# A change to a kernel

A Trainium2 kernel in Tile for eight cores. Each change is traced through the code before it is run; then its result is given, and at the end why.

## The inputs

From the reference program:

~~~python
kernel_name = 'mk_xattn_ffn_d2_seqx_r4_dc2b4e'
~~~

The reference program's inputs, by name, type and shape, before any split over the cores:

~~~text
x: bfloat16 [8, 256, 256]
ctx_1024: bfloat16 [8, 256, 256]
L0_xattn_Wq: bfloat16 [256, 256]
L0_xattn_bq: bfloat16 [256]
L0_xattn_Wk: bfloat16 [256, 256]
L0_xattn_bk: bfloat16 [256]
L0_xattn_Wv: bfloat16 [256, 256]
L0_xattn_bv: bfloat16 [256]
L0_xattn_Wo: bfloat16 [256, 256]
L0_xattn_bo: bfloat16 [256]
L0_ffn_router_weight: bfloat16 [8, 256]
L0_ffn_w1: bfloat16 [8, 512, 256]
L0_ffn_w2: bfloat16 [8, 256, 256]
L1_xattn_Wq: bfloat16 [256, 256]
L1_xattn_bq: bfloat16 [256]
L1_xattn_Wk: bfloat16 [256, 256]
L1_xattn_bk: bfloat16 [256]
L1_xattn_Wv: bfloat16 [256, 256]
L1_xattn_bv: bfloat16 [256]
L1_ffn_router_w: bfloat16 [8, 256]
L1_ffn_actor_w1: bfloat16 [50, 256]
L1_ffn_actor_b1: bfloat16 [50]
L1_ffn_actor_w2: bfloat16 [6, 50]
L1_ffn_actor_b2: bfloat16 [6]
L1_ffn_gate_w: bfloat16 [8, 672, 256]
L1_ffn_up_w: bfloat16 [8, 672, 256]
L1_ffn_down_w: bfloat16 [8, 256, 672]
~~~

## The kernel

This version passes the check below. Lines that stand in the diff are not repeated here, as marked.

~~~python
import concourse.bass as bass
from concourse import mybir
from concourse.masks import make_identity
BF = mybir.dt.bfloat16
H16 = mybir.dt.float16
F = mybir.dt.float32
A = mybir.ActivationFunctionType
AX = mybir.AxisListType
OP = mybir.AluOpType
EPS = 1e-5
RG = [list(range(8))]
def input_shard_spec():
    b = ("core_a", "core_b", "hbm")
    return {"x": (b, None, None), "ctx_1024": (b, None, None)}
def kernel(tc, ins, outs):
    nc = tc.nc
    from contextlib import ExitStack
# ... lines 18 to 34 stand in the diff
            eng.dma_start(out=t[:], in_=full(key).rearrange("(k p) n -> p k n", p=128))
            W[key] = t
        def loadrow(key, n, eng):
# ... lines 38 to 98 stand in the diff
        nc.vector.tensor_copy(identb[:], ident[:])
# ... lines 100 to 129 stand in the diff
                    for k in range(2):
                        nc.tensor.matmul(o, KW[l][:, k, 4 * g:4 * g + 4, :].rearrange("p h d -> p (h d)"), ctxT[:, k, :], start=(k == 0), stop=False)
                    nc.tensor.matmul(o, KB[l][:, 4 * g:4 * g + 4, :].rearrange("p h d -> p (h d)"), ones[0:1, :], start=False, stop=True)
                nc.scalar.activation(kt[:, 2 * gp:2 * gp + 2, :].rearrange("p g s -> p (g s)"), pt[:], A.Copy, scale=0.25)
# ... lines 134 to 140 stand in the diff
                    nc.tensor.matmul(o, ctxT[:, k, kb * 128:(kb + 1) * 128], W[f"L{l}_xattn_Wv"][:, k, :], start=(k == 0), stop=False)
# ... lines 142 to 214 stand in the diff
            nc.vector.reciprocal(rc[:], ov[:, :, 16])
            rcb = rc[:].unsqueeze(2).to_broadcast([128, 16, 16])
            xo = wk.tile([128, 256], F, name=f"xo{t}")
# ... lines 218 to 229 stand in the diff
                nc.vector.tensor_tensor(out=xo[:], in0=po[:, 0:256], in1=src, op=OP.add)
            else:
                cx = wk.tile([128, 256], F, name="cxf")
# ... lines 233 to 242 stand in the diff
            for k in range(2):
                nc.tensor.transpose(pt[:, 64 + 64 * k:64 + 64 * k + 50], aw1n[:, k * 128:(k + 1) * 128], identb[0:50, 0:50])
            nc.tensor.transpose(pt[0:50, 256:262], aw2n[:], identb[0:6, 0:6])
            r = cst.tile([128, 4, 8], BF, name="rT")
            nc.vector.tensor_copy(r[:].rearrange("p a b -> p (a b)"), pt[:, 0:32])
            rT.append(r)
            a1 = cst.tile([128, 2, 50], BF, name="a1T")
            nc.vector.tensor_copy(a1[:], pt[:, 64:192].rearrange("p (k a) -> p k a", k=2)[:, :, 0:50])
# ... lines 251 to 304 stand in the diff
                nc.vector.max_index(mi[:], mx[:], al[:])
                kf = wk.tile([128, 1], F, name="kf")
# ... lines 307 to 431 stand in the diff
            inc = cc.remote_dma_broadcast_einops(every[:], mf, remote_sem=recv, repeat="R p f -> S p R f")
            cc.wait_inc(recv, inc, acquire=[every[:]])
        o = outs[0][:, :, :].rearrange("r (t p) h -> p r t h", p=128)
        ev = every[:].rearrange("p r (t h) -> p r t h", t=2)
        for t in range(2):
            (nc.sync if t == 0 else nc.scalar).dma_start(out=o[:, :, t, :], in_=ev[:, :, t, :])
~~~

## The check

Each version is built for the chip and then run in the instruction-level simulator with its race detector on. The run must end, and the outputs must be finite and agree with the reference within bounds. A version can fail by a data race, a semaphore race, a deadlock, NaN or inf, wrong values, a read of memory that it has not written, or a refusal by the build. The simulator fills memory that was never written with NaN and refuses most reads of bytes that still belong to an earlier tile. Tile gives a tile its slot at its first write; tiles of one tag take their slots in the order in which the code first writes them, while other ready work may be reordered; a deadlock over slots is found when the kernel is built.

## Change 1, to the kernel above

~~~diff
--- before.py
+++ after.py
@@ -18,17 +18,15 @@
     with ExitStack() as es:
         cst = es.enter_context(tc.sbuf_pool(name="cst", bufs=1))
         wk = es.enter_context(tc.sbuf_pool(name="wk", bufs=2))
-        wk3 = es.enter_context(tc.sbuf_pool(name="wk3", bufs=4))
-        pp = es.enter_context(tc.psum_pool(name="pp", bufs=8))
-        def ps(name, dt=F):
-            return pp.tile([128, 512 if dt == F else 1024], dt, tag="ps", name=name)
+        wk4 = es.enter_context(tc.sbuf_pool(name="wk4", bufs=6))
+        pst = es.enter_context(tc.psum_pool(name="pst", bufs=2))
+        pgu = es.enter_context(tc.psum_pool(name="pgu", bufs=4))
+        pmi = es.enter_context(tc.psum_pool(name="pmi", bufs=2))
+        def bank(pool, name, dt=F):
+            return pool.tile([128, 512 if dt == F else 1024], dt, tag="b", name=name)
         def full(name):
             ap = ins[name]
             return ap[tuple(slice(None) for _ in ap.shape)]
-        xb = cst.tile([128, 2, 256], BF, name="xb")
-        nc.sync.dma_start(out=xb[:], in_=full("x").rearrange("o (t p) h -> p (o t) h", p=128))
-        ctxT = cst.tile([128, 2, 256], BF, name="ctxT")
-        nc.sync.dma_start_transpose(out=ctxT[:], in_=full("ctx_1024").rearrange("o s h -> (o s) h"))
         W = {}
         def loadw(key, eng):
             t = cst.tile([128, 2, 256], BF, name=key)
@@ -38,61 +36,36 @@
             t = cst.tile([1, n], BF, name=key)
             eng.dma_start(out=t[:], in_=full(key).unsqueeze(0))
             W[key] = t
+        ctxT = cst.tile([128, 2, 256], BF, name="ctxT")
+        nc.sync.dma_start_transpose(out=ctxT[:], in_=full("ctx_1024").rearrange("o s h -> (o s) h"))
+        xb = cst.tile([128, 2, 256], BF, name="xb")
+        nc.scalar.dma_start(out=xb[:], in_=full("x").rearrange("o (t p) h -> p (o t) h", p=128))
         loadw("L0_xattn_Wk", nc.scalar)
         loadw("L0_xattn_Wq", nc.scalar)
-        loadrow("L0_xattn_bk", 256, nc.scalar)
-        loadrow("L0_xattn_bq", 256, nc.scalar)
-        loadw("L0_xattn_Wv", nc.sync)
-        loadrow("L0_xattn_bv", 256, nc.sync)
-        loadw("L0_xattn_Wo", nc.sync)
-        loadrow("L0_xattn_bo", 256, nc.sync)
-        rwn = cst.tile([8, 2, 256], BF, name="rwn")
-        nc.sync.dma_start(out=rwn[:, 0, :], in_=full("L0_ffn_router_weight"))
-        nc.sync.dma_start(out=rwn[:, 1, :], in_=full("L1_ffn_router_w"))
-        aw1n = cst.tile([50, 256], BF, name="aw1n")
-        nc.sync.dma_start(out=aw1n[:], in_=full("L1_ffn_actor_w1"))
-        aw2n = cst.tile([6, 50], BF, name="aw2n")
-        nc.sync.dma_start(out=aw2n[:], in_=full("L1_ffn_actor_w2"))
-        w1T, w2T = [], []
+        loadrow("L0_xattn_bk", 256, nc.gpsimd)
+        loadrow("L0_xattn_bq", 256, nc.gpsimd)
+        loadw("L0_xattn_Wv", nc.scalar)
+        loadrow("L0_xattn_bv", 256, nc.gpsimd)
+        loadw("L0_xattn_Wo", nc.scalar)
+        loadrow("L0_xattn_bo", 256, nc.gpsimd)
+        w1T, w2T, gT, uT, dT = [], [], [], [], []
         w1f = full("L0_ffn_w1").rearrange("e i h -> (e i) h")
         w2f = full("L0_ffn_w2").rearrange("e h i -> (e h) i")
-        def ldw1(c):
-            t = cst.tile([128, 2, 1024], BF, name=f"w1T{c}")
-            nc.sync.dma_start_transpose(out=t[:], in_=w1f[c * 1024:(c + 1) * 1024, :])
-            w1T.append(t)
-        def ldw2(c):
-            t = cst.tile([128, 2, 1024], BF, name=f"w2T{c}")
-            nc.sync.dma_start_transpose(out=t[:], in_=w2f[c * 1024:(c + 1) * 1024, :])
-            w2T.append(t)
-        ldw1(0)
-        ldw1(1)
-        ldw2(0)
-        for k in ("Wk", "Wv", "Wq"):
-            loadw("L1_xattn_" + k, nc.sync)
-        for k in ("bk", "bv", "bq"):
-            loadrow("L1_xattn_" + k, 256, nc.sync)
-        loadrow("L1_ffn_actor_b1", 50, nc.sync)
-        loadrow("L1_ffn_actor_b2", 6, nc.sync)
-        ldw1(2)
-        ldw1(3)
-        ldw2(1)
         gf = full("L1_ffn_gate_w").rearrange("e i h -> (e i) h")
         uf = full("L1_ffn_up_w").rearrange("e i h -> (e i) h")
         df = full("L1_ffn_down_w").rearrange("e h i -> (e h) i")
-        gT, uT, dT = [], [], []
+        def ldT(lst, name, shape, src):
+            t = cst.tile(shape, BF, name=f"{name}{len(lst)}")
+            nc.sync.dma_start_transpose(out=t[:], in_=src)
+            lst.append(t)
         for c in range(4):
-            t = cst.tile([128, 2, 1344], BF, name=f"gT{c}")
-            nc.sync.dma_start_transpose(out=t[:], in_=gf[c * 1344:(c + 1) * 1344, :])
-            gT.append(t)
-            t = cst.tile([128, 2, 1344], BF, name=f"uT{c}")
-            nc.sync.dma_start_transpose(out=t[:], in_=uf[c * 1344:(c + 1) * 1344, :])
-            uT.append(t)
-            t = cst.tile([128, 5, 512], BF, name=f"dT{c}")
-            nc.sync.dma_start_transpose(out=t[:], in_=df[c * 512:(c + 1) * 512, 0:640])
-            dT.append(t)
-        dn = cst.tile([128, 2, 8, 32], BF, name="dn")
-        for b in range(2):
-            nc.sync.dma_start(out=dn[:, b], in_=df[:, 640:672].rearrange("(e b p) i -> b p e i", b=2, p=128)[b])
+            ldT(w1T, "w1T", [128, 2, 1024], w1f[c * 1024:(c + 1) * 1024, :])
+            if c % 2 == 0:
+                ldT(w2T, "w2T", [128, 2, 1024], w2f[c * 512:c * 512 + 1024, :])
+        for c in range(4):
+            ldT(gT, "gT", [128, 2, 1344], gf[c * 1344:(c + 1) * 1344, :])
+            ldT(uT, "uT", [128, 2, 1344], uf[c * 1344:(c + 1) * 1344, :])
+            ldT(dT, "dT", [128, 5, 512], df[c * 512:(c + 1) * 512, 0:640])
         ident = cst.tile([128, 128], H16, name="ident")
         make_identity(nc, ident[:])
         identb = cst.tile([128, 128], BF, name="identb")
@@ -100,30 +73,35 @@
         ones = cst.tile([1, 256], BF, name="ones")
         nc.vector.memset(ones[:], 1.0)
         tri = cst.tile([128, 8, 8], F, name="tri")
-        nc.gpsimd.memset(tri[:], 0.0)
-        for e in range(1, 8):
-            nc.gpsimd.memset(tri[:, e, 0:e], 1.0)
+        econ = cst.tile([128, 8], F, name="econ")
         mhalf = cst.tile([128, 1], F, name="mhalf")
+        shift = cst.tile([128, 1], F, name="shift")
         nc.vector.memset(mhalf[:], -0.5)
+        nc.vector.memset(shift[:], -3.0)
+        rwn = cst.tile([8, 2, 256], BF, name="rwn")
+        aw1n = cst.tile([50, 256], BF, name="aw1n")
+        aw2n = cst.tile([6, 50], BF, name="aw2n")
+        dn = cst.tile([128, 2, 8, 32], BF, name="dn")
         QW, KW, QB, KB, KT, VA = {}, {}, {}, {}, {}, {}
+        for l, eng in ((0, nc.vector), (1, nc.gpsimd)):
+            for nm, dst, dstb in (("k", KW, KB), ("q", QW, QB)):
+                dst[l] = cst.tile([128, 2, 16, 32], BF, name=f"W{nm}P{l}")
+                dstb[l] = cst.tile([1, 16, 32], BF, name=f"b{nm}P{l}")
+                if l == 0:
+                    eng.memset(dst[l][:], 0.0)
+                    eng.memset(dstb[l][:], 0.0)
         def prep_pads(l, eng):
             p = f"L{l}_xattn_"
-            for nm, dst in (("k", KW), ("q", QW)):
-                t = cst.tile([128, 2, 16, 32], BF, name=f"W{nm}P{l}")
-                eng.memset(t[:], 0.0)
-                eng.tensor_copy(t[:, :, :, 0:16], W[p + "W" + nm][:].rearrange("p k (h d) -> p k h d", d=16))
-                dst[l] = t
-            for nm, dst in (("k", KB), ("q", QB)):
-                t = cst.tile([1, 16, 32], BF, name=f"b{nm}P{l}")
-                eng.memset(t[:], 0.0)
-                eng.tensor_copy(t[:, :, 0:16], W[p + "b" + nm][:].rearrange("p (h d) -> p h d", d=16))
-                if nm == "k":
-                    eng.memset(t[:, :, 16:17], 4.0)
-                dst[l] = t
+            for nm, dst, dstb in (("k", KW, KB), ("q", QW, QB)):
+                if l == 1:
+                    eng.memset(dst[l][:], 0.0)
+                    eng.memset(dstb[l][:], 0.0)
+                eng.tensor_copy(dst[l][:, :, :, 0:16], W[p + "W" + nm][:].rearrange("p k (h d) -> p k h d", d=16))
+                eng.tensor_copy(dstb[l][:, :, 0:16], W[p + "b" + nm][:].rearrange("p (h d) -> p h d", d=16))
         def prep_kv(l):
             kt = cst.tile([128, 4, 256], H16, name=f"KT{l}")
             for gp in range(2):
-                pt = ps("kps")
+                pt = bank(pgu, "kps")
                 for gi in range(2):
                     g = gp * 2 + gi
                     o = pt[:, gi * 256:(gi + 1) * 256]
@@ -134,7 +112,7 @@
             KT[l] = kt
             va = cst.tile([128, 2, 16, 17], H16, name=f"VA{l}")
             nc.gpsimd.memset(va[:, :, :, 16:17], 1.0)
-            pt = ps("vps")
+            pt = bank(pgu, "vps")
             for kb in range(2):
                 o = pt[:, kb * 256:(kb + 1) * 256]
                 for k in range(2):
@@ -142,73 +120,56 @@
                 nc.tensor.matmul(o, ones[0:1, 0:128], W[f"L{l}_xattn_bv"][:], start=False, stop=True)
             nc.vector.tensor_copy(va[:, :, :, 0:16], pt[:].rearrange("p (k h d) -> p k h d", k=2, d=16))
             VA[l] = va
-        negm = []
-        for i in range(4):
-            t = cst.tile([128, 16, 32], H16, name=f"negm{i}")
-            nc.gpsimd.memset(t[:], 0.0)
-            negm.append(t)
         def layernorm_T(src, tag):
             st = wk.tile([128, 6], F, name="st")
             mv = wk.tile([128, 2], F, name="mv")
-            rs = wk.tile([128, 1], F, name="rs")
             nc.vector.bn_stats(st[:], src)
             nc.vector.bn_aggr(mv[:], st[:])
-            nc.gpsimd.tensor_scalar(out=rs[:], in0=mv[:, 1:2], scalar1=EPS, scalar2=None, op0=OP.add)
             rstd = wk.tile([128, 1], F, name="rstd")
-            nc.gpsimd.tensor_tensor(out=rstd[:], in0=rs[:], in1=mhalf[:], op=OP.pow)
+            nc.gpsimd.tensor_scalar(out=rstd[:], in0=mv[:, 1:2], scalar1=EPS, scalar2=-0.5, op0=OP.add, op1=OP.pow)
             xn = wk.tile([128, 256], H16, name="xn")
             nc.vector.tensor_scalar(out=xn[:], in0=src, scalar1=mv[:, 0:1], scalar2=rstd[:], op0=OP.subtract, op1=OP.mult)
-            pt = ps("xTps", H16)
+            pt = bank(pmi, "xTps", H16)
             for k in range(2):
                 nc.tensor.transpose(pt[:, k * 128:(k + 1) * 128], xn[:, k * 128:(k + 1) * 128], ident[:])
             hT = wk.tile([128, 2, 128], H16, name="hT" + tag)
             nc.scalar.activation(hT[:].rearrange("p k t -> p (k t)"), pt[:, 0:256], A.Copy)
             return hT
+        lastexp = [None]
         def attention(l, t, src):
             hT = layernorm_T(src, "a")
-            nm = negm[2 * l + t]
-            qps = ps("qps")
-            for g in range(4):
-                o = qps[:, g * 128:(g + 1) * 128]
-                for k in range(2):
-                    nc.tensor.matmul(o, QW[l][:, k, 4 * g:4 * g + 4, :].rearrange("p h d -> p (h d)"), hT[:, k, :], start=(g == 0 and k == 0), stop=False, skip_group_check=True)
-                nc.tensor.matmul(o, QB[l][:, 4 * g:4 * g + 4, :].rearrange("p h d -> p (h d)"), ones[0:1, 0:128], start=False, stop=False, skip_group_check=True)
+            qps = bank(pmi, "qps")
             q1 = wk.tile([128, 4, 128], H16, name="q1")
-            nc.scalar.activation(q1[:].rearrange("p g t -> p (g t)"), qps[:], A.Copy)
-            q2 = wk.tile([128, 4, 128], H16, name="q2")
-            E = wk.tile([128, 2, 4, 2, 2, 128], H16, name="E")
             for gp in range(2):
-                sb = [ps(f"s{j}") for j in range(4)]
                 for gi in range(2):
                     g = 2 * gp + gi
-                    for j in range(4):
-                        r = slice(32 * j, 32 * j + 32)
-                        nc.tensor.matmul(sb[j][:, gi * 256:(gi + 1) * 256], q1[r, g, :], KT[l][r, g, :], start=True, stop=True)
-                for j in range(4):
-                    h0 = 8 * gp + j
-                    nc.vector.tensor_reduce(out=nm[:, h0:h0 + 5:4, 16], in_=sb[j][:].rearrange("p (g s) -> p g s", g=2), axis=AX.X, op=OP.max, negate=True)
-                for gi in range(2):
-                    g = 2 * gp + gi
-                    nc.tensor.matmul(qps[:, g * 128:(g + 1) * 128], nm[:, 4 * g:4 * g + 4, :].rearrange("p h d -> p (h d)"), ident[:], start=False, stop=True, skip_group_check=True)
-                nc.scalar.activation(q2[:, 2 * gp:2 * gp + 2, :].rearrange("p g t -> p (g t)"), qps[:, gp * 256:(gp + 1) * 256], A.Copy)
-            ops = ps("ops")
+                    o = qps[:, g * 128:(g + 1) * 128]
+                    for k in range(2):
+                        nc.tensor.matmul(o, QW[l][:, k, 4 * g:4 * g + 4, :].rearrange("p h d -> p (h d)"), hT[:, k, :], start=(k == 0), stop=False)
+                    nc.tensor.matmul(o, QB[l][:, 4 * g:4 * g + 4, :].rearrange("p h d -> p (h d)"), ones[0:1, 0:128], start=False, stop=True)
+            nc.scalar.activation(q1[:].rearrange("p g t -> p (g t)"), qps[:], A.Copy)
+            ops = bank(pmi, "ops")
             first = True
             for gp in range(2):
-                sb = [ps(f"st{j}") for j in range(4)]
-                for kb in range(2):
-                    for gi in range(2):
-                        g = 2 * gp + gi
-                        for j in range(4):
-                            r = slice(32 * j, 32 * j + 32)
+                for j in range(4):
+                    r = slice(32 * j, 32 * j + 32)
+                    sb = bank(pst, "st")
+                    E = wk4.tile([128, 2, 2, 128], H16 if l == 0 else BF, name=f"E{l}")
+                    for kb in range(2):
+                        for gi in range(2):
+                            g = 2 * gp + gi
                             c = (kb * 2 + gi) * 128
-                            nc.tensor.matmul(sb[j][:, c:c + 128], KT[l][r, g, kb * 128:(kb + 1) * 128], q2[r, g, :], start=True, stop=True)
-                for j in range(4):
-                    nc.scalar.activation(E[:, gp, j].rearrange("p a b c -> p (a b c)"), sb[j][:], A.Exp)
-                for j in range(4):
+                            nc.tensor.matmul(sb[:, c:c + 128], KT[l][r, g, kb * 128:(kb + 1) * 128], q1[r, g, :], start=True, stop=True)
+                    ef = E[:].rearrange("p a b c -> p (a b c)")
+                    if l == 0:
+                        ei = nc.scalar.activation(ef, sb[:], A.Exp, bias=shift[:])
+                    else:
+                        ei = nc.scalar.activation(ef, sb[:], A.Exp)
+                    lastexp[0] = ei
                     for gi in range(2):
                         h = 8 * gp + 4 * gi + j
                         for kb in range(2):
-                            nc.tensor.matmul(ops[:, h * 17:h * 17 + 17], E[:, gp, j, kb, gi, :], VA[l][:, kb, h, :], start=first, stop=(kb == 1), skip_group_check=True)
+                            nc.tensor.matmul(ops[:, h * 17:h * 17 + 17], E[:, kb, gi, :], VA[l][:, kb, h, :], start=first, stop=(kb == 1), skip_group_check=True)
                             first = False
             ov = ops[:, 0:272].rearrange("p (h d) -> p h d", d=17)
             rc = wk.tile([128, 16], F, name="rc")
@@ -218,12 +179,12 @@
             if l == 0:
                 cx = wk.tile([128, 256], H16, name="cx")
                 nc.vector.tensor_tensor(out=cx[:].rearrange("p (h d) -> p h d", d=16), in0=ov[:, :, 0:16], in1=rcb, op=OP.mult)
-                pt = ps("cTps", H16)
+                pt = bank(pmi, "cTps", H16)
                 for k in range(2):
                     nc.tensor.transpose(pt[:, k * 128:(k + 1) * 128], cx[:, k * 128:(k + 1) * 128], ident[:])
                 cT = wk.tile([128, 2, 128], H16, name="cT")
                 nc.scalar.activation(cT[:].rearrange("p k t -> p (k t)"), pt[:, 0:256], A.Copy)
-                po = ps("wops")
+                po = bank(pmi, "wops")
                 for k in range(2):
                     nc.tensor.matmul(po[:, 0:256], cT[:, k, :], W["L0_xattn_Wo"][:, k, :], start=(k == 0), stop=False)
                 nc.tensor.matmul(po[:, 0:256], ones[0:1, 0:128], W["L0_xattn_bo"][:], start=False, stop=True)
@@ -233,10 +194,19 @@
                 nc.vector.tensor_tensor(out=cx[:].rearrange("p (h d) -> p h d", d=16), in0=ov[:, :, 0:16], in1=rcb, op=OP.mult)
                 nc.vector.tensor_tensor(out=xo[:], in0=cx[:], in1=src, op=OP.add)
             return xo
-        rT = []
-        aT = {}
+        rT, aT, dL = [], {}, []
         def prep_router():
-            pt = ps("rwps", BF)
+            nc.gpsimd.dma_start(out=rwn[:, 0, :], in_=full("L0_ffn_router_weight"))
+            nc.gpsimd.dma_start(out=rwn[:, 1, :], in_=full("L1_ffn_router_w"))
+            nc.gpsimd.dma_start(out=aw1n[:], in_=full("L1_ffn_actor_w1"))
+            nc.gpsimd.dma_start(out=aw2n[:], in_=full("L1_ffn_actor_w2"))
+            loadrow("L1_ffn_actor_b1", 50, nc.gpsimd)
+            loadrow("L1_ffn_actor_b2", 6, nc.gpsimd)
+            nc.gpsimd.memset(tri[:], 0.0)
+            for e in range(1, 8):
+                nc.gpsimd.memset(tri[:, e, 0:e], 1.0)
+            nc.gpsimd.memset(econ[:], 2.718281828459045)
+            pt = bank(pmi, "rwps", BF)
             for l in range(2):
                 for k in range(2):
                     nc.tensor.transpose(pt[:, (2 * l + k) * 8:(2 * l + k) * 8 + 8], rwn[:, l, k * 128:(k + 1) * 128], identb[0:8, 0:8])
@@ -251,54 +221,55 @@
             a2 = cst.tile([50, 6], BF, name="a2T")
             nc.vector.tensor_scalar(out=a2[:], in0=pt[0:50, 256:262], scalar1=0.5, scalar2=None, op0=OP.mult)
             aT["1"], aT["2"] = a1, a2
-        def router(l, t, hT, mode):
-            lp = ps("lps")
+        def router(l, t, hT, half):
+            lp = bank(pmi, "lps")
             for k in range(2):
                 nc.tensor.matmul(lp[:, 0:8], hT[:, k, :], rT[0][:, 2 * l + k, :], start=(k == 0), stop=(k == 1))
             lg = wk.tile([128, 8], F, name="lg")
             nc.vector.tensor_copy(lg[:], lp[:, 0:8])
+            m8 = wk.tile([128, 1], F, name="m8")
+            nc.vector.tensor_reduce(out=m8[:], in_=lg[:], axis=AX.X, op=OP.max)
             gt = wk.tile([128, 8, 8], F, name="gt")
             eq = wk.tile([128, 8, 8], F, name="eq")
             lj = lg[:].unsqueeze(1).to_broadcast([128, 8, 8])
             le = lg[:].unsqueeze(2).to_broadcast([128, 8, 8])
+            gp = nc.gpsimd
             nc.vector.tensor_tensor(out=gt[:], in0=lj, in1=le, op=OP.is_gt)
             nc.vector.tensor_tensor(out=eq[:], in0=lj, in1=le, op=OP.is_equal)
-            nc.vector.tensor_tensor(out=eq[:], in0=eq[:], in1=tri[:], op=OP.mult)
-            nc.vector.tensor_tensor(out=gt[:], in0=gt[:], in1=eq[:], op=OP.add)
+            gp.tensor_tensor(out=eq[:], in0=eq[:], in1=tri[:], op=OP.mult)
+            gp.tensor_tensor(out=gt[:], in0=gt[:], in1=eq[:], op=OP.add)
+            ex = wk.tile([128, 8], F, name="ex")
+            gp.tensor_scalar(out=ex[:], in0=lg[:], scalar1=m8[:], scalar2=None, op0=OP.subtract)
+            gp.tensor_tensor(out=ex[:], in0=econ[:], in1=ex[:], op=OP.pow)
             rk = wk.tile([128, 8], F, name="rk")
             nc.vector.tensor_reduce(out=rk[:], in_=gt[:], axis=AX.X, op=OP.add)
-            m8 = wk.tile([128, 1], F, name="m8")
-            nc.vector.tensor_reduce(out=m8[:], in_=lg[:], axis=AX.X, op=OP.max, negate=True)
-            ex = wk.tile([128, 8], F, name="ex")
             cb = wk.tile([128, 8], F, name="cb")
             sm = wk.tile([128, 1], F, name="sm")
             rsm = wk.tile([128, 1], F, name="rsm")
-            cbb = wk.tile([128, 8], H16, name="cbb")
-            half = 0.5 if mode == "tanh" else 1.0
+            sc = wk.tile([128, 8], F, name=f"sc{t}")
             if l == 0:
-                nc.scalar.activation(ex[:], lg[:], A.Exp, bias=m8[:])
                 nc.vector.scalar_tensor_tensor(out=cb[:], in0=rk[:], scalar=1.5, in1=ex[:], op0=OP.is_lt, op1=OP.mult)
                 nc.vector.tensor_reduce(out=sm[:], in_=cb[:], axis=AX.X, op=OP.add)
             else:
-                nc.scalar.activation(ex[:], lg[:], A.Exp, bias=m8[:], accum_out=sm[:])
-                ap = ps("aps")
+                nc.vector.tensor_reduce(out=sm[:], in_=ex[:], axis=AX.X, op=OP.add)
+                ap = bank(pmi, "aps")
                 for k in range(2):
                     nc.tensor.matmul(ap[0:50, 0:128], aT["1"][:, k, :], hT[:, k, :], start=(k == 0), stop=False)
                 nc.tensor.matmul(ap[0:50, 0:128], W["L1_ffn_actor_b1"][:], ones[0:1, 0:128], start=False, stop=True)
                 ax = wk.tile([50, 128], F, name="ax")
                 nc.vector.tensor_copy(ax[:], ap[0:50, 0:128])
                 a2 = wk.tile([50, 128], F, name="a2")
-                nc.scalar.activation(a2[:], ap[0:50, 0:128], A.Square)
-                nc.vector.tensor_scalar(out=a2[:], in0=a2[:], scalar1=0.044715, scalar2=1.0, op0=OP.mult, op1=OP.add)
-                nc.vector.tensor_tensor(out=a2[:], in0=a2[:], in1=ax[:], op=OP.mult)
+                gp.tensor_tensor(out=a2[:], in0=ax[:], in1=ax[:], op=OP.mult)
+                gp.tensor_scalar(out=a2[:], in0=a2[:], scalar1=0.044715, scalar2=1.0, op0=OP.mult, op1=OP.add)
+                gp.tensor_tensor(out=a2[:], in0=a2[:], in1=ax[:], op=OP.mult)
                 nc.scalar.activation(a2[:], a2[:], A.Tanh, scale=0.7978845608028654)
                 ag = wk.tile([50, 128], H16, name="ag")
                 nc.vector.scalar_tensor_tensor(out=ag[:], in0=a2[:], scalar=1.0, in1=ax[:], op0=OP.add, op1=OP.mult)
-                nc.tensor.matmul(lp[:, 64:70], ag[:], aT["2"][:], start=True, stop=False)
-                nc.tensor.matmul(lp[:, 64:70], ones[0:1, 0:128], W["L1_ffn_actor_b2"][:], start=False, stop=True)
+                nc.tensor.matmul(ap[:, 256:262], ag[:], aT["2"][:], start=True, stop=False)
+                nc.tensor.matmul(ap[:, 256:262], ones[0:1, 0:128], W["L1_ffn_actor_b2"][:], start=False, stop=True)
                 al = wk.tile([128, 8], F, name="al")
-                nc.vector.memset(al[:], -1e30)
-                nc.vector.tensor_scalar(out=al[:, 0:6], in0=lp[:, 64:70], scalar1=-30.0, scalar2=30.0, op0=OP.max, op1=OP.min)
+                gp.memset(al[:], -1e30)
+                nc.vector.tensor_scalar(out=al[:, 0:6], in0=ap[:, 256:262], scalar1=-30.0, scalar2=30.0, op0=OP.max, op1=OP.min)
                 mx = wk.tile([128, 8], F, name="mx")
                 mi = wk.tile([128, 8], mybir.dt.uint32, name="mi")
                 nc.vector.max(mx[:], al[:])
@@ -307,125 +278,112 @@
                 nc.vector.tensor_copy(kf[:], mi[:, 0:1])
                 nc.vector.scalar_tensor_tensor(out=cb[:], in0=rk[:], scalar=kf[:], in1=ex[:], op0=OP.is_le, op1=OP.mult)
             nc.vector.reciprocal(rsm[:], sm[:])
-            nc.vector.tensor_scalar(out=cbb[:], in0=cb[:], scalar1=rsm[:], scalar2=half, op0=OP.mult, op1=OP.mult)
-            sbc = wk.tile([128, 8, 128], H16, name="sbc")
-            xs = wk.tile([128, 8, 2, 128], H16, name="xs")
-            for hf in range(2):
-                bp = ps("bps")
-                for ei in range(4):
-                    e = hf * 4 + ei
-                    nc.tensor.matmul(bp[:, ei * 128:(ei + 1) * 128], cbb[:, e:e + 1].to_broadcast([128, 128]), ident[:], start=True, stop=True)
-                nc.scalar.activation(sbc[:, hf * 4:hf * 4 + 4, :].rearrange("p e t -> p (e t)"), bp[:], A.Copy)
-                for k in range(2):
-                    nc.vector.tensor_tensor(out=xs[:, hf * 4:hf * 4 + 4, k, :], in0=sbc[:, hf * 4:hf * 4 + 4, :], in1=hT[:, k, :].unsqueeze(1).to_broadcast([128, 4, 128]), op=OP.mult)
-            return xs
-        dL = []
+            nc.vector.tensor_scalar(out=sc[:], in0=cb[:], scalar1=rsm[:], scalar2=half, op0=OP.mult, op1=OP.mult)
+            return sc
         def prep_dl():
-            pt = ps("dlps", BF)
+            for b in range(2):
+                nc.gpsimd.dma_start(out=dn[:, b], in_=df[:, 640:672].rearrange("(e b p) i -> b p e i", b=2, p=128)[b])
+            pt = bank(pmi, "dlps", BF)
             for gq in range(2):
                 for b in range(2):
                     nc.tensor.transpose(pt[:, (gq * 2 + b) * 128:(gq * 2 + b) * 128 + 128], dn[:, b, 4 * gq:4 * gq + 4, :].rearrange("p e i -> p (e i)"), identb[:])
             d = cst.tile([128, 2, 256], BF, name="dL")
             nc.vector.tensor_copy(d[:].rearrange("p a b -> p (a b)"), pt[:, 0:512])
             dL.append(d)
-        def units0():
-            for e2 in range(4):
-                blks = []
-                for ei in range(2):
-                    for b in range(2):
-                        e = 2 * e2 + ei
-                        c = ei * 512 + b * 128
-                        blks.append((
-                            [w1T[e2][:, k, c:c + 128] for k in range(2)],
-                            [([w1T[e2][:, k, c + 256:c + 384] for k in range(2)], e, 0, 128)],
-                            w2T[e // 4][:, b, (e % 4) * 256:(e % 4) * 256 + 256],
-                        ))
-                yield blks
-        def units1():
-            blks = []
-            for e in range(8):
-                c, ei = e // 2, e % 2
-                for b in range(5):
-                    o = ei * 672 + b * 128
-                    blks.append((
-                        [gT[c][:, k, o:o + 128] for k in range(2)],
-                        [([uT[c][:, k, o:o + 128] for k in range(2)], e, 0, 128)],
-                        dT[c][:, b, ei * 256:ei * 256 + 256],
-                    ))
-                    if len(blks) == 4:
-                        yield blks
-                        blks = []
-            if not dL:
-                prep_dl()
+        def mgu(l, e, b):
+            if l == 0:
+                c = (e % 2) * 512 + b * 128
+                w = w1T[e // 2]
+                return [w[:, k, c:c + 128] for k in range(2)], [w[:, k, c + 256:c + 384] for k in range(2)], w2T[e // 4][:, b, (e % 4) * 256:(e % 4) * 256 + 256]
+            c, ei = e // 2, e % 2
+            o = ei * 672 + b * 128
+            return [gT[c][:, k, o:o + 128] for k in range(2)], [uT[c][:, k, o:o + 128] for k in range(2)], dT[c][:, b, ei * 256:ei * 256 + 256]
+        def act(ps, mode):
+            a = wk4.tile([128, 256], H16, name="a")
+            s = wk4.tile([128, 256], H16, name="s")
+            if mode == "silu":
+                si = nc.scalar.activation(s[:], ps[:, 0:256], A.Silu)
+                tc.add_manual_dep(si.ins, lastexp[0].ins.name, mybir.DependencyInfo(mybir.DependencyClass.NoSync, mybir.DependencyReason.DATA), reason="one table switch")
+                nc.vector.tensor_tensor(out=a[:], in0=s[:], in1=ps[:, 256:512], op=OP.mult)
+            else:
+                nc.scalar.activation(s[:], ps[:, 0:256], A.Tanh, scale=0.5)
+                p = wk4.tile([128, 256], H16, name="p")
+                nc.vector.scalar_tensor_tensor(out=p[:], in0=s[:], scalar=1.0, in1=ps[:, 0:256], op0=OP.add, op1=OP.mult)
+                nc.vector.tensor_tensor(out=a[:], in0=p[:], in1=ps[:, 256:512], op=OP.mult)
+            return a
+        def moe(l, t, src, mode, dst):
+            hT = layernorm_T(src, f"m{t}")
+            half = 0.5 if mode == "tanh" else 1.0
+            sc = router(l, t, hT, half)
+            nbk = 2 if l == 0 else 5
+            blocks = [(e, b) for e in range(8) for b in range(nbk)]
+            acc = wk.tile([128, 256], F, name=f"acc{t}")
+            y = None
+            for i in range(0, len(blocks), 2):
+                ps = bank(pgu, "gu")
+                ws = [mgu(l, *blocks[i + ii]) for ii in range(2)]
+                for ii in range(2):
+                    for k in range(2):
+                        nc.tensor.matmul(ps[:, ii * 128:ii * 128 + 128], ws[ii][0][k], hT[:, k, :], start=(k == 0), stop=(k == 1))
+                for ii in range(2):
+                    for k in range(2):
+                        nc.tensor.matmul(ps[:, 256 + ii * 128:256 + ii * 128 + 128], ws[ii][1][k], hT[:, k, :], start=(k == 0), stop=(k == 1))
+                a = act(ps, mode)
+                for ii in range(2):
+                    e, b = blocks[i + ii]
+                    if b == 0:
+                        y = bank(pmi, "y")
+                    nc.tensor.matmul(y[:, 0:256], a[:, ii * 128:ii * 128 + 128], ws[ii][2], start=(b == 0), stop=(b == nbk - 1))
+                    if b == nbk - 1:
+                        last = l == 0 and e == 7
+                        nc.vector.scalar_tensor_tensor(out=dst if last else acc[:], in0=y[:, 0:256], scalar=sc[:, e:e + 1], in1=src if e == 0 else acc[:], op0=OP.mult, op1=OP.add)
+            if l == 0:
+                return
+            scr = wk.tile([128, 8, 32], H16, name="scr")
+            nc.gpsimd.tensor_copy(scr[:], sc[:].unsqueeze(2).to_broadcast([128, 8, 32]))
+            bp = bank(pmi, "bp")
             for gq in range(2):
-                blks.append((None, gq, dL[0][:, gq, :]))
-            yield blks
-        def moe(l, t, src, mode):
-            hT = layernorm_T(src, f"m{t}")
-            xs = router(l, t, hT, mode)
-            y = ps("y")
-            units = list(units0() if l == 0 else units1())
-            nb = sum(len(u) for u in units)
-            n = 0
-            for blks in units:
-                w = len(blks) * 128
-                gp, up = ps("gps"), ps("ups")
-                for i, (gw, uw, dw) in enumerate(blks):
-                    sl = slice(i * 128, i * 128 + 128)
-                    if gw is not None:
+                nc.tensor.matmul(bp[:, gq * 128:gq * 128 + 128], scr[:, 4 * gq:4 * gq + 4, :].rearrange("p e i -> p (e i)"), ident[:], start=True, stop=True)
+            sbc = wk.tile([128, 256], H16, name="sbc")
+            nc.scalar.activation(sbc[:], bp[:, 0:256], A.Copy)
+            ps = bank(pgu, "gul")
+            for gq in range(2):
+                for ei in range(4):
+                    e = 4 * gq + ei
+                    c, o = e // 2, (e % 2) * 672 + 640
+                    r = slice(32 * ei, 32 * ei + 32)
+                    for wi, w in enumerate((gT, uT)):
+                        sl = slice(wi * 256 + gq * 128, wi * 256 + gq * 128 + 128)
                         for k in range(2):
-                            nc.tensor.matmul(gp[:, sl], gw[k], hT[:, k, :], start=(k == 0), stop=(k == 1))
-                        (wk_, e, _, _), = uw
-                        for k in range(2):
-                            nc.tensor.matmul(up[:, sl], wk_[k], xs[:, e, k, :], start=(k == 0), stop=(k == 1))
-                    else:
-                        gq = uw
-                        for ei in range(4):
-                            e = 4 * gq + ei
-                            c, o = e // 2, (e % 2) * 672 + 640
-                            r = slice(32 * ei, 32 * ei + 32)
-                            for k in range(2):
-                                nc.tensor.matmul(gp[r, sl], gT[c][:, k, o:o + 32], hT[:, k, :], start=(k == 0), stop=(k == 1), tile_position=(0, 32 * ei), skip_group_check=True)
-                            for k in range(2):
-                                nc.tensor.matmul(up[r, sl], uT[c][:, k, o:o + 32], xs[:, e, k, :], start=(k == 0), stop=(k == 1), tile_position=(0, 32 * ei), skip_group_check=True)
-                a = wk3.tile([128, 512], H16, name="a")
-                s = wk3.tile([128, 512], H16, name="s")
-                if mode == "silu":
-                    nc.scalar.activation(s[:, 0:w], gp[:, 0:w], A.Silu)
-                    nc.vector.tensor_tensor(out=a[:, 0:w], in0=s[:, 0:w], in1=up[:, 0:w], op=OP.mult)
-                else:
-                    nc.scalar.activation(s[:, 0:w], gp[:, 0:w], A.Tanh, scale=0.5)
-                    p = wk3.tile([128, 512], H16, name="p")
-                    nc.vector.scalar_tensor_tensor(out=p[:, 0:w], in0=s[:, 0:w], scalar=1.0, in1=gp[:, 0:w], op0=OP.add, op1=OP.mult)
-                    nc.vector.tensor_tensor(out=a[:, 0:w], in0=p[:, 0:w], in1=up[:, 0:w], op=OP.mult)
-                for i, (gw, uw, dw) in enumerate(blks):
-                    nc.tensor.matmul(y[:, 0:256], a[:, i * 128:i * 128 + 128], dw, start=(n == 0), stop=(n == nb - 1))
-                    n += 1
-            return y
+                            nc.tensor.matmul(ps[r, sl], w[c][:, k, o:o + 32], hT[:, k, :], start=(k == 0), stop=(k == 1), tile_position=(0, 32 * ei), skip_group_check=True)
+            a = act(ps, mode)
+            a2 = wk.tile([128, 256], H16, name="aL")
+            nc.vector.tensor_tensor(out=a2[:], in0=a[:], in1=sbc[:], op=OP.mult)
+            y = bank(pmi, "y")
+            for gq in range(2):
+                nc.tensor.matmul(y[:, 0:256], a2[:, gq * 128:gq * 128 + 128], dL[0][:, gq, :], start=(gq == 0), stop=(gq == 1))
+            nc.vector.tensor_tensor(out=dst, in0=y[:, 0:256], in1=acc[:], op=OP.add)
         prep_pads(0, nc.vector)
         prep_kv(0)
-        x = [xb[:, t, :] for t in range(2)]
-        x1 = [None, None]
-        x2 = [None, None]
-        x3 = [None, None]
-        x1[0] = attention(0, 0, x[0])
+        x1a = attention(0, 0, xb[:, 0, :])
+        x1b = attention(0, 1, xb[:, 1, :])
         prep_router()
+        for k in ("Wk", "Wv", "Wq"):
+            loadw("L1_xattn_" + k, nc.gpsimd)
+        for k in ("bk", "bv", "bq"):
+            loadrow("L1_xattn_" + k, 256, nc.gpsimd)
         prep_pads(1, nc.gpsimd)
-        x1[1] = attention(0, 1, x[1])
-        def fin(l, t, src, y):
-            xo = wk.tile([128, 256], F, name=f"xm{t}")
-            nc.vector.tensor_tensor(out=xo[:], in0=y[:, 0:256], in1=src, op=OP.add)
-            return xo
-        x2[0] = fin(0, 0, x1[0][:], moe(0, 0, x1[0][:], "tanh"))
+        x2 = [cst.tile([128, 256], F, name=f"x2{t}") for t in range(2)]
+        moe(0, 0, x1a[:], "tanh", x2[0][:])
         prep_kv(1)
-        x3[0] = attention(1, 0, x2[0][:])
-        x2[1] = fin(0, 1, x1[1][:], moe(0, 1, x1[1][:], "tanh"))
-        x3[1] = attention(1, 1, x2[1][:])
+        prep_dl()
+        x3a = attention(1, 0, x2[0][:])
+        moe(0, 1, x1b[:], "tanh", x2[1][:])
+        x3b = attention(1, 1, x2[1][:])
         mine = cst.tile([128, 2, 256], BF, name="mine")
         every = cst.tile([128, 8, 512], BF, name="every")
-        for t in range(2):
-            y = moe(1, t, x3[t][:], "silu")
-            nc.vector.tensor_tensor(out=mine[:, t, :], in0=y[:, 0:256], in1=x3[t][:], op=OP.add)
+        moe(1, 0, x3a[:], "silu", mine[:, 0, :])
+        moe(1, 1, x3b[:], "silu", mine[:, 1, :])
         mf = mine[:].rearrange("p t h -> p (t h)")
         with tc.collective(replica_groups=RG, shared_outs=[every[:]], sems=1) as cc:
             (recv,) = cc.sems
~~~

### Trace

1. Hunks in order.
 - Pools: `pp` (8 banks, tag `ps`) becomes `pst` (2), `pgu` (4) and `pmi` (2), all tag `b`. `wk3` with 4 buffers becomes `wk4` with 6.
 - Loads move among sync, scalar and gpsimd queues; `ldT` replaces `ldw1`/`ldw2` and the gate/up/down loops.
 - Constants: `econ` and `shift` are new; `tri`, `rwn`, `aw1n`, `aw2n` and `dn` are filled later. `KW/QW/KB/QB` are allocated early, and the 4.0 in the k bias row is gone.
 - `layernorm_T`: one gpsimd `tensor_scalar` with add then pow.
 - `attention`: no max pass, no `q2`, no `negm`; one `st` bank per `j`, with per-`j` `E{l}`.
 - `router`: exponential by `econ` pow on gpsimd; returns `sc` instead of `xs`.
 - `moe`: per-expert `y`, combined into `acc{t}`; the 32-row leftovers run as a separate tail. A manual dep joins Silu to the last Exp.
 - Main order: both layer-0 attentions first, then router prep and L1 loads.

2. Banks: 2 + 4 + 2 = 8, each tile being 512 F or 1024 two-byte elements, 2 KiB. That is exactly the eight banks the Trainium skill gives for PSUM. All visible `ps(...)` calls are converted or removed; `kps`, `vps`, `rwps`, `dlps`, `lps` and `aps` are among the converted.

3. Can `pmi`, with two slots, lock? In attention the order is `xTps`, `qps`, `ops`, `cTps`, `wops`. `ops` needs the slot of `xTps`, which ends at the `hT` copy; `qps` ends at the `q1` copy; `cTps` takes that slot while `ops` is held until `cx` is computed. In the layer-1 router, `lp` has its only read in `nc.vector.tensor_copy(lg[:], lp[:, 0:8])`, and the actor logits now sit in `ap[:, 256:262]`, so one tile is live. In `moe` only one `y` is being summed, and the previous one waits only for its own vector read. The tail writes `bp`, then `y`. No tile needs a later `pmi` tile beyond its neighbour in order to end.

4. `pst`: for `j` = 0..3, `sb` alternates over two banks. `j`=2 waits for the Exp of `j`=0, which needs an `E` slot of six; an `E` ends at its `ops` matmuls. `VA[l]` and `ops` are already available, so the chain drains. Row tiles `j` and `j+2` share a bank only after the ScalarE read between them, so two row tiles do not write one bank together.

5. `pgu`: `kps` and `vps` each end at one copy. `gu` ends in `act`, whose Silu also depends on `lastexp[0]`. At trace time of `moe(1, 0)` that is the last Exp of `attention(1, 1)`, which stands earlier in the code. Could `moe(1, 0)` hold four `gu` banks that this Exp needs? `attention(1, 1)` uses `pst` and `pmi` only, and its input `x2[1]` needs the `gu` tiles of `moe(0, 1)`, first written before those of `moe(1, 0)`. Its `pmi` tiles also precede. Both ends of the edge are on ScalarE, so NoSync suffices, and the call gives the later instruction first and the earlier one's name second. No cycle.

6. SBUF. `cst`: transposed weights 16384 + 8192 + 21504 + 21504 + 20480 = 88064 bytes per partition; remaining constants are about 45 KiB. `wk` is about 12 KiB doubled, and `wk4` is 3584 × 6 = 21504. The total is near 180 KiB, well under 208 KiB.

7. Is dropping the 4.0 consistent? It carried the negated maximum through column 16 of `q2`. Now `q1` has zeros in 16..31 from `QB` and `QW`, as the pads are zero for both layers (`if l == 0` early, `if l == 1` inside `prep_pads`). Scores equal q·k·0.25 unchanged, and softmax is indifferent to a constant shift, as column 16 of `VA` sums the same `E`.

8. Range of `E`. Layer 0 is fp16 with `bias=shift[:]`, −3: overflow needs a score above about 14. Layer 1 is bf16, whose range is that of fp32, with fp32 sums. The draw is not printed, so the size of layer-0 scores is not provable here; queries come from normalised rows and a factor 0.25 is applied. This remains a small NaN/inf risk. Mixing BF `E` with H16 `VA` resembles BF `QW` with H16 `hT`: neither side is fp32.

9. `has_written`. `qps`: each 128-column group runs k=0 (start), k=1, bias (stop) before the next start, so a clear hits only finished groups. `gu`: gate ii=0, gate ii=1, up ii=0, up ii=1, each two matmuls, likewise finished. `ops`: only the first of 32 matmuls has start, and disjoint 17-column slices overwrite at kb=0 and add at kb=1. Tail: in quadrant `ei`, gate and up groups run in sequence, and all 512 columns of four quadrants are written before `act` reads them.

10. Indices. Layer 0, e=0, b=0: `w1T[0]` columns 0:128 gate, 256:384 up; e=3, b=1: `w1T[1]` 640:768 and 896:1024; e=7, b=1: the same slices of `w1T[3]`, with `w2T[1][:, 1, 768:1024]`. `w2f[c * 512:c * 512 + 1024]` at c=0, 2 gives 0:1024 and 1024:2048, the old halves. Layer 1 pairs: i=0 (0,0),(0,1); i=4 (0,4),(1,0): `y` of expert 0 stops and is read, then a new `y` is taken; i=38 (7,3),(7,4). Forty blocks divide evenly.

11. Combination. e=0 adds `src`, later ones `acc`; in layer 0 e=7 writes `dst`. In layer 1 the tail adds `acc` into `mine`. Scaling after the down projection is equivalent because `sc` is per token, on partitions of `y`. In the tail the token is a column, so `scr` × `ident` gives `sc[t, 4gq+ei]` at row 32·ei+i, column gq·128+t, matching `a`. The 0.5 for tanh is in `sc`.

12. Router: `m8` is no longer negated and is subtracted, then `econ` pow gives exp. `sm` sums `cb` in layer 0 and all `ex` in layer 1, as before. `econ`, `tri`, `rT` and actor rows are filled in `prep_router()`, ahead of every `moe`. `dL` is filled by `prep_dl()` before `moe(1, 0)`.

13. Legality. Each gpsimd operand (`mv`, `lg`, `ax`, `gt`, `eq`, `sc` among them) is SBUF. Vector operations on `ps` or `y` take one PSUM tensor, the other being `s`, `p`, `acc` or `src`. The fused add/pow on gpsimd uses two immediates; the Trainium skill does not say whether pow is accepted there, though tensor pow was already run on that engine. All DMA transposes stay on sync, so there is one transposing stream.

14. Slot reuse in `wk`: `xo0`, `xo1`, `acc0`, `acc1`, `sc0`, `sc1` are each made twice with two buffers. `x1b` is live through `moe(0, 1)`, while `xo1` is taken again only in its second slot. `mhalf` is written but unread, harmless.

15. Weighing: no ordering, space or index fault was found. The riskiest new access is the unshifted-by-maximum fp16 `E0`, held by `bias=shift[:]`, which leaves scores up to about 14. The forecast is a pass, with overflow there and the gpsimd pow form as the residual risks.

Verdict before the run: it passes the check (chance of passing: 83 in 100).

### Result

The version was refused by the build.

~~~text
AssertionError: tensor_scalar on nc.gpsimd: op0=add and op1=pow must each be one of bypass, add, subtract, mult, max, min, is_equal, is_gt, is_ge, is_le, is_lt, the Pool engine's TENSOR_SCALAR op set (neuron-cc: NCC_IXCG966 "Instruction engine check failed (Pool)"; a bit-vector op pair is a Vector-engine-only form there, NCC_IBIR766). not_equal and the bit-vector ops run on nc.vector.tensor_scalar; divide, pow, mod and abs_max on neither engine's tensor_scalar
~~~

## Trying a fix

The build refuses op0=add with op1=pow in a tensor_scalar on nc.gpsimd, because pow is outside that instruction's op set there. The pair stands in `layernorm_T`, in the line the change added: `scalar1=EPS, scalar2=-0.5, op0=OP.add, op1=OP.pow`. Step 13 left its legality open and leaned on the earlier tensor pow, which is a `tensor_tensor`, a different instruction. The message says that pow runs on neither engine's tensor_scalar, so moving the line to nc.vector would not help. The repair has to compute (variance + EPS) to the power -0.5 with accepted forms: an add alone into `rs`, then the `tensor_tensor` pow with `mhalf`, which is still filled with -0.5. The other printed gpsimd tensor_scalar calls use only subtract, mult and add, and the router's pow is already a `tensor_tensor`.

~~~diff
--- before.py
+++ after.py
@@ -127,5 +127,7 @@
             nc.vector.bn_aggr(mv[:], st[:])
             rstd = wk.tile([128, 1], F, name="rstd")
-            nc.gpsimd.tensor_scalar(out=rstd[:], in0=mv[:, 1:2], scalar1=EPS, scalar2=-0.5, op0=OP.add, op1=OP.pow)
+            rs = wk.tile([128, 1], F, name="rs")
+            nc.gpsimd.tensor_scalar(out=rs[:], in0=mv[:, 1:2], scalar1=EPS, scalar2=None, op0=OP.add)
+            nc.gpsimd.tensor_tensor(out=rstd[:], in0=rs[:], in1=mhalf[:], op=OP.pow)
             xn = wk.tile([128, 256], H16, name="xn")
             nc.vector.tensor_scalar(out=xn[:], in0=src, scalar1=mv[:, 0:1], scalar2=rstd[:], op0=OP.subtract, op1=OP.mult)
~~~

Both restored instructions passed the build in the kernel before the change, and all their operands are SBUF columns written before use. `rs` adds one small tag with two buffers, harmless against the space left. What the refusal may have hidden is the rest of the change: the fp16 range of the layer-0 exponentials, the two-slot `pmi` pool, the manual dependency and the bf16 `E1` against fp16 `VA`. None shows a fault on paper, so a pass is likely. Chance of passing: 82 in 100.

The patched version passed the check.

The run confirms the split: the build accepts the add into `rs` and the `tensor_tensor` pow with `mhalf`, and no second fault shows in the check; the patched version was not run on a chip. The patch cures the fault rather than quieting the check. It gives up only the fusion in `layernorm_T`, and the rest of change 1 stays. No other printed gpsimd `tensor_scalar` needs mending.

## Why change 1 failed

The message supplies the deciding rule: each operation of a `tensor_scalar` on `nc.gpsimd` has to be in that instruction's own closed set, whatever another instruction on the same engine accepts. Before the change the power was not in a `tensor_scalar` at all: `scalar2=None` left that instruction with the add alone, and `mhalf` carried the exponent as a tensor operand.

On a chip. The build refuses this version, so no program exists and nothing reaches a chip.

The trace in hindsight. Step 13 went wrong. It met the deciding instruction, left its legality open, and took comfort in "tensor pow was already run on that engine". That carries a `tensor_tensor` permission over to `tensor_scalar`, a different instruction with its own operation set. The removed lines were a hint, not proof: the passing code built a constant tile, `mhalf`, only to feed the power through `tensor_tensor`. Change 1 itself does the same with `econ`.

Step 14 called `mhalf` "written but unread, harmless"; that orphaned operand marked the place where the legal form had been dropped. Step 15 named both residual risks but ranked fp16 overflow in `E0` first. The patched version keeps that exponential and passed, so the check met no inf or NaN from it on the tested inputs.

To carry over. When a change adds or alters a `tensor_scalar` on `nc.gpsimd`, by a fusion or otherwise, check each of its operations against that instruction's own set; `pow` accepted in `tensor_tensor` says nothing for `tensor_scalar`. A constant tile left without a reader is a cue to ask why the operand existed.
